# A change to a kernel

A Trainium2 kernel in Tile. Each change is traced through the code before it is run; then its result is given, and at the end why.

## The inputs

From the reference program:

~~~python
kernel_name = 'mk_adj_ffn_d2_adj_256_032f1b'
~~~

The reference program's inputs, by name, type and shape:

~~~text
x: float32 [128, 64, 256]
adj: int32 [128, 64, 64]
L0_gnn_W: float32 [256, 256]
L0_gnn_a: float32 [512, 1]
L0_ffn_router_w: float32 [8, 256]
L0_ffn_w1: float32 [8, 256, 256]
L0_ffn_b1: float32 [8, 256]
L0_ffn_w2: float32 [8, 256, 256]
L0_ffn_b2: float32 [8, 256]
L1_gnn_W: float32 [256, 256]
L1_gnn_a: float32 [512, 1]
L1_ffn_Wg: float32 [256, 8]
L1_ffn_bg: float32 [8]
L1_ffn_bias: float32 [8]
L1_ffn_W1: float32 [8, 256, 512]
L1_ffn_b1: float32 [8, 512]
L1_ffn_W2: float32 [8, 512, 256]
L1_ffn_b2: float32 [8, 256]
~~~

## The kernel

This version passes the check below.

~~~python
from contextlib import ExitStack
import concourse.bass as bass
import concourse.tile as tile
from concourse import mybir
from concourse.masks import make_identity, make_upper_triangular
from concourse._compat import with_exitstack
F32 = mybir.dt.float32
I32 = mybir.dt.int32
AF = mybir.ActivationFunctionType
ALU = mybir.AluOpType
AX = mybir.AxisListType
SP = mybir.EngineType.SP
ORDERED = {SP, mybir.EngineType.PE, mybir.EngineType.DVE, mybir.EngineType.Activation}
P = 128
NG = 64
D = 256
KD = D // P
E = 8
TT = 4
TB = TT * P
NEG_BIG = 9000000000000000.0
LN_EPS = 1e-5
ALPHA = 0.2
SL = 256
ST = SL // P
ROW = [D + 2, D + 4]
META = D
@with_exitstack
def adj_ffn_kernel(
    ctx: ExitStack,
    tc: tile.TileContext,
    x: bass.AP,
    adj: bass.AP,
    gnn_w: list,
    gnn_a: list,
    router: list,
    w1: list,
    b1: list,
    w2: list,
    b2: list,
    bg: bass.AP,
    gbias: bass.AP,
    out: bass.AP,
):
    nc = tc.nc
    N = x.shape[0]
    NT = N // P
    NB = N // TB
    CUT = NB // 2 + 1
    CAP = N + 2 * SL
    SB = 2 * TB // SL
    FIRST = 3
    LAG = 2
    SF = SB * LAG + E - 1
    KS = (2 * LAG + 2) * SB // 2
    HC = [w.shape[2] // P for w in w1]
    O2 = [KD * h * P for h in HC]
    OB2 = [o + h * D for o, h in zip(O2, HC)]
    OB1 = [o + D for o in OB2]
    WC = [o + h for o, h in zip(OB1, HC)]
    const = ctx.enter_context(tc.tile_pool(name="const", bufs=1))
    work = ctx.enter_context(tc.tile_pool(name="work", bufs=3))
    small = ctx.enter_context(tc.tile_pool(name="small", bufs=2))
    slot = ctx.enter_context(tc.tile_pool(name="slot", bufs=2))
    ps_c = ctx.enter_context(tc.tile_pool(name="ps_c", bufs=2, space=bass.MemoryType.PSUM))
    ps_s = ctx.enter_context(tc.tile_pool(name="ps_s", bufs=1, space=bass.MemoryType.PSUM))
    x_t = x.rearrange("(b t p) d -> b p t d", t=TT, p=P)
    adj_t = adj.rearrange("(b t p) j -> b p t j", t=TT, p=P)
    out_t = out.rearrange("(b t p) d -> b p t d", t=TT, p=P)
    def dram(name, shape):
        return nc.dram_tensor(name, shape, F32, kind="Internal").ap()
    lists = [dram(f"lists{l}", (E * CAP + E * SL, ROW[l])) for l in range(2)]
    bcat = [dram(f"bcat{l}", (E, P, D + HC[l])) for l in range(2)]
    mid = dram("mid", (N, D))
    res = [dram(f"res{i}", (2 * N, D)) for i in range(2)]
    mid_t = mid.rearrange("(b t p) d -> b p t d", t=TT, p=P)
    res_t = [r.rearrange("(b t p k) d -> b p t (k d)", t=TT, p=P, k=2) for r in res]
    sums_t = [mid_t, out_t]
    def part(b):
        return int(b >= CUT)
    ctx.enter_context(tc.manual_schedule(engines=ORDERED))
    ident = const.tile([P, P], F32, name="ident")
    make_identity(nc, ident)
    imod = const.tile([P, NG], F32, name="imod")
    nc.gpsimd.tensor_tensor(imod, ident[:, 0:NG], ident[:, NG : 2 * NG], ALU.add)
    same = const.tile([P, P], F32, name="same")
    nc.gpsimd.memset(same, 0.0)
    for g in range(2):
        r = slice(g * NG, (g + 1) * NG)
        nc.gpsimd.memset(same[r, r], 1.0)
    nhalf = const.tile([P, TT], F32, name="nhalf")
    nc.gpsimd.memset(nhalf, -0.5)
    before = const.tile([P, P], F32, name="before")
    make_upper_triangular(nc, before, 1.0, diag=False)
    ones = const.tile([P, P], F32, name="ones")
    nc.gpsimd.memset(ones, 1.0)
    order = const.tile([P, E], F32, name="order")
    eidx = const.tile([P, E + 1], F32, name="eidx")
    start = const.tile([P, E], F32, name="start")
    upto = const.tile([P, E, E], F32, name="upto")
    nc.gpsimd.memset(upto, 0.0)
    for e in range(E):
        nc.gpsimd.memset(order[:, e : e + 1], float(E - e))
        nc.gpsimd.memset(eidx[:, e : e + 1], float(e))
        nc.gpsimd.memset(start[:, e : e + 1], float(e * CAP))
        nc.gpsimd.memset(upto[:, e, 0 : e + 1], 1.0)
    nc.gpsimd.memset(eidx[:, E : E + 1], float(E))
    pad = const.tile([P, ST, ROW[1]], F32, name="pad")
    nc.gpsimd.memset(pad, 0.0)
    nc.gpsimd.memset(pad[:, :, META : META + 1], float(2 * N))
    nc.gpsimd.memset(pad[:, :, META + 1 : META + 2], -1.0)
    pT_bd = [const.tile([P, TT, P], F32, name=f"pT_bd{i}") for i in range(3)]
    for t in pT_bd:
        nc.gpsimd.memset(t, 0.0)
    gw, av = [], []
    def load_gw(l):
        gw.append(const.tile([P, KD, D + 2], F32, name=f"gw{l}"))
        av.append(const.tile([P, KD, 2], F32, name=f"av{l}"))
        nc.sync.dma_start(
            out=gw[l][:, :, 0:D], in_=gnn_w[l].rearrange("(k p) f -> p k f", p=P)
        )
        nc.sync.dma_start(out=av[l], in_=gnn_a[l])
    def make_gw(l):
        wt = work.tile([P, KD, D], F32, tag="xt", name=f"wt{l}", bufs=2)
        for o in range(KD):
            pt = ps_c.tile([P, D], F32, tag="a", name=f"pwt{l}_{o}")
            for k in range(KD):
                nc.tensor.transpose(
                    pt[:, k * P : (k + 1) * P], gw[l][:, k, o * P : (o + 1) * P], ident
                )
            nc.scalar.copy(wt[:, o, :], pt)
        for k in range(KD):
            pa = ps_c.tile([P, 2], F32, tag="a", name=f"pa{l}_{k}")
            for o in range(KD):
                nc.tensor.matmul(
                    pa,
                    lhsT=wt[:, o, k * P : (k + 1) * P],
                    rhs=av[l][:, o, :],
                    start=(o == 0),
                    stop=(o == KD - 1),
                )
            nc.scalar.copy(gw[l][:, k, D : D + 2], pa)
    rw = [const.tile([P, KD, E], F32, name=f"rw{l}") for l in range(2)]
    gb2 = const.tile([P, 2, E], F32, name="gb2")
    def load_router():
        for l in range(2):
            nc.sync.dma_start(out=rw[l], in_=router[l].rearrange("(k p) e -> p k e", p=P))
        nc.sync.dma_start(out=gb2[:, 0, :], in_=bg.partition_broadcast(P))
        nc.sync.dma_start(out=gb2[:, 1, :], in_=gbias.partition_broadcast(P))
    def counted(name, shape, pattern, base, mult):
        ti = work.tile(shape, I32, tag="ee", name=f"{name}_i")
        nc.gpsimd.iota(ti, pattern=pattern, base=base, channel_multiplier=mult)
        t = const.tile(shape, F32, name=name)
        nc.vector.tensor_copy(t, ti)
        return t
    def gather_biases(l):
        tb = work.tile([P, E, D + HC[l]], F32, tag="yb", name=f"tb{l}", bufs=2)
        nc.sync.dma_start(
            out=tb[:, :, 0:D],
            in_=b2[l].rearrange("e d -> (e d)").partition_broadcast(P).rearrange(
                "p (e d) -> p e d", e=E
            ),
        )
        nc.sync.dma_start(out=tb[:, :, D : D + HC[l]], in_=b1[l])
        if l == 0:
            nc.vector.tensor_scalar(tb[:, :, 0:D], tb[:, :, 0:D], -2.0, None, ALU.add)
        return tb
    def put_biases(l, tb):
        nc.sync.dma_start(out=bcat[l].rearrange("e p d -> p e d"), in_=tb)
    def ln_stats(xb, name):
        st = small.tile([P, TT, 6], F32, tag="st", name=f"st_{name}")
        mv = small.tile([P, TT, 2], F32, tag="mv", name=f"mv_{name}", bufs=4)
        for t in range(TT):
            nc.vector.bn_stats(st[:, t, :], xb[:, t, :])
            nc.vector.bn_aggr(mv[:, t, :], st[:, t, :])
        ve = small.tile([P, TT], F32, tag="ve", name=f"ve_{name}")
        nc.vector.tensor_scalar(ve, mv[:, :, 1], LN_EPS, None, ALU.add)
        rs = small.tile([P, TT], F32, tag="rs", name=f"rs_{name}", bufs=4)
        nc.gpsimd.tensor_tensor(rs, ve, nhalf, ALU.pow)
        return mv, rs
    def ln_apply(xb, stats, outs, name):
        mv, rs = stats
        nb = small.tile([P, TT], F32, tag="nb", name=f"nb_{name}", bufs=4)
        nc.vector.scalar_tensor_tensor(nb, mv[:, :, 0], -1.0, rs, ALU.mult, ALU.mult)
        for t in range(TT):
            nc.scalar.activation(
                outs(t), xb[:, t, :], AF.Identity, bias=nb[:, t : t + 1], scale=rs[:, t : t + 1]
            )
        return nb
    def transposed(src, tag, ptag, name, both):
        xt = work.tile([P, KD, TB], F32, tag=tag, name=f"xt_{name}", bufs=2)
        for k in range(KD):
            pt = ps_c.tile([P, TB], F32, tag=ptag, name=f"pt_{name}_{k}")
            for t in range(TT):
                nc.tensor.transpose(
                    pt[:, t * P : (t + 1) * P], src[:, t, k * P : (k + 1) * P], ident
                )
            if k % 2 == 0 and not both:
                nc.vector.tensor_copy(xt[:, k, :], pt)
            else:
                nc.scalar.copy(xt[:, k, :], pt)
        return xt
    def attend(l, b, blk):
        name = f"g{l}_{b}"
        xs, yb, ai = blk["in"]
        if l > 0:
            for t in range(TT):
                for k in range(2):
                    nc.vector.scalar_tensor_tensor(
                        xs[:, t, :],
                        yb[:, t, k * D : (k + 1) * D],
                        cs[:, b * TT + t, k : k + 1],
                        xs[:, t, :],
                        ALU.mult,
                        ALU.add,
                    )
        yield
        stats = ln_stats(xs, name)
        m = work.tile([P, TT, NG], F32, tag="cap", name=f"cap_{name}")
        nc.gpsimd.tensor_scalar(m, ai, 0.0, -NEG_BIG, ALU.is_le, ALU.mult)
        yield
        xn = work.tile([P, TT, D], F32, tag="xn", name=f"xn_{name}", bufs=2)
        ln_apply(xs, stats, lambda t: xn[:, t, :], name)
        yield
        xt = transposed(xn, "xt", "a", name, l == 0 and b < FIRST)
        yield
        wh = work.tile([P, TT, D + 2], F32, tag="wh", name=f"wh_{name}")
        for t in range(TT):
            pw = ps_c.tile([P, D + 2], F32, tag="a", name=f"pw_{name}_{t}")
            for k in range(KD):
                nc.tensor.matmul(
                    pw,
                    lhsT=xt[:, k, t * P : (t + 1) * P],
                    rhs=gw[l][:, k, :],
                    start=(k == 0),
                    stop=(k == KD - 1),
                )
            nc.scalar.copy(wh[:, t, :], pw)
        yield
        sm2 = work.tile([P, TT, NG], F32, tag="sm2", name=f"sm2_{name}")
        nc.vector.tensor_tensor(
            sm2,
            imod.unsqueeze(1).to_broadcast([P, TT, NG]),
            wh[:, :, D + 1 : D + 2].to_broadcast([P, TT, NG]),
            ALU.mult,
        )
        yield
        pe = ps_c.tile([P, TT, NG], F32, tag="a", name=f"pe_{name}")
        nc.tensor.matmul(pe, lhsT=same, rhs=sm2, start=True, stop=False)
        nc.tensor.matmul(
            pe,
            lhsT=ident,
            rhs=wh[:, :, D : D + 1].to_broadcast([P, TT, NG]),
            start=False,
            stop=True,
        )
        ee = work.tile([P, TT, NG], F32, tag="ee", name=f"ee_{name}")
        if l == 1:
            nc.scalar.copy(ee, pe)
            nc.vector.scalar_tensor_tensor(ee, ee, ALPHA, ee, ALU.mult, ALU.max)
            nc.vector.tensor_tensor(ee, ee, m, ALU.add)
        else:
            nc.vector.tensor_tensor(ee, pe, m, ALU.add)
        mx = small.tile([P, TT], F32, tag="emx", name=f"emx_{name}")
        nc.vector.tensor_reduce(mx, ee, AX.X, ALU.max, negate=True)
        sm = small.tile([P, TT], F32, tag="esm", name=f"esm_{name}")
        for t in range(TT):
            nc.scalar.activation(
                ee[:, t, :], ee[:, t, :], AF.Exp, bias=mx[:, t : t + 1],
                accum_out=sm[:, t : t + 1],
            )
        yield
        rc = small.tile([P, TT], F32, tag="erc", name=f"erc_{name}")
        nc.vector.reciprocal(rc, sm)
        nc.vector.tensor_tensor(ee, ee, rc.unsqueeze(2).to_broadcast([P, TT, NG]), ALU.mult)
        yield
        pp = ps_c.tile([NG, TT, P], F32, tag="a", name=f"pp_{name}")
        for t in range(TT):
            nc.tensor.transpose(pp[:, t, :], ee[:, t, :], ident)
        pT = pT_bd[(NB * l + b) % 3]
        nc.vector.tensor_copy(pT[0:NG, :, 0:NG], pp[:, :, 0:NG])
        nc.scalar.copy(pT[NG:P, :, NG:P], pp[:, :, NG:P])
        yield
        po, ex = [], []
        for h in range(TT // 2):
            po.append(ps_c.tile([P, 2, D], F32, tag="a", name=f"po_{name}_{h}"))
            for j in range(2):
                nc.tensor.matmul(
                    po[h][:, j, :],
                    lhsT=pT[:, 2 * h + j, :],
                    rhs=wh[:, 2 * h + j, 0:D],
                    start=True,
                    stop=True,
                )
            ex.append(work.tile([P, 2, D], F32, tag="ex", name=f"ex_{name}_{h}"))
            nc.scalar.activation(ex[h], po[h], AF.Exp)
        yield
        xb = work.tile([P, TT, D], F32, tag="xb", name=f"xb_{name}")
        blk["xb"] = xb
        rs = [slice(2 * h, 2 * h + 2) for h in range(TT // 2)]
        for h, r in enumerate(rs):
            nc.vector.scalar_tensor_tensor(xb[:, r, :], po[h], 0.0, xs[:, r, :], ALU.max, ALU.add)
        yield
        for h, r in enumerate(rs):
            nc.vector.scalar_tensor_tensor(
                xb[:, r, :], ex[h], 1.0, xb[:, r, :], ALU.min, ALU.add
            )
    def largest(lg, name):
        mx = small.tile([P, TT], F32, tag="mx", name=f"mx_{name}", bufs=4)
        nc.vector.tensor_reduce(mx, lg, AX.X, ALU.max)
        eq = small.tile([P, TT, E], F32, tag="eq", name=f"eq_{name}")
        nc.vector.tensor_tensor(
            eq, lg, mx.unsqueeze(2).to_broadcast([P, TT, E]), ALU.is_equal
        )
        nc.vector.tensor_tensor(
            eq, eq, order.unsqueeze(1).to_broadcast([P, TT, E]), ALU.mult
        )
        mo = small.tile([P, TT], F32, tag="mo", name=f"mo_{name}", bufs=4)
        nc.vector.tensor_reduce(mo, eq, AX.X, ALU.max)
        oh = small.tile([P, TT, E], F32, tag="oh", name=f"oh_{name}", bufs=4)
        nc.vector.tensor_tensor(
            oh, eq, mo.unsqueeze(2).to_broadcast([P, TT, E]), ALU.is_equal
        )
        return mx, mo, oh
    cs = const.tile([P, NT, 2], F32, name="cs")
    base = [start, start]
    done = [None, None]
    written = [[], []]
    filled = [[], []]
    summed = []
    def unordered(group, ins, keep=()):
        tc.declare_no_dep(
            ins.ins, group=group, keep=[i.ins for i in keep], reason="different rows"
        )
        tc.add_to_no_dep_group(group, ins.ins)
    def route(l, b, blk):
        name = f"r{l}_{b}"
        xb = blk["xb"]
        stats = ln_stats(xb, name)
        yield
        tn = work.tile([P, TT, ROW[1]], F32, tag="tn", name=f"tn_{name}")
        nb = ln_apply(xb, stats, lambda t: tn[:, t, 0:D], name)
        if l == 0:
            rs1 = small.tile([P, TT], F32, tag="rs1", name=f"rs1_{name}")
            nc.vector.tensor_scalar(rs1, stats[1], 1.0, None, ALU.add)
        yield
        tT = transposed(tn, "tT", "r", name, l == 0 and b < FIRST)
        yield
        pl = ps_c.tile([P, TT, E], F32, tag="r", name=f"pl_{name}")
        for t in range(TT):
            for k in range(KD):
                nc.tensor.matmul(
                    pl[:, t, :],
                    lhsT=tT[:, k, t * P : (t + 1) * P],
                    rhs=rw[l][:, k, :],
                    start=(k == 0),
                    stop=(k == KD - 1),
                )
        lg = small.tile([P, TT, E], F32, tag="lg", name=f"lg_{name}")
        if l == 0:
            nc.vector.tensor_copy(lg, pl)
        else:
            nc.vector.tensor_tensor(lg, pl, gb2[:, 0:1, :].to_broadcast([P, TT, E]), ALU.add)
            nc.vector.tensor_tensor(lg, lg, gb2[:, 1:2, :].to_broadcast([P, TT, E]), ALU.add)
        m1, o1, oh1 = largest(lg, f"{name}a")
        if l == 0:
            for t in range(TT):
                nc.scalar.activation(
                    xb[:, t, :], xb[:, t, :], AF.Identity, bias=nb[:, t : t + 1],
                    scale=rs1[:, t : t + 1],
                )
        ins = nc.gpsimd.dma_start(out=sums_t[l][b], in_=xb)
        if l == 1:
            unordered("sums", ins)
            summed.append(ins)
        yield
        l2 = small.tile([P, TT, E], F32, tag="l2", name=f"l2_{name}")
        nc.vector.scalar_tensor_tensor(l2, oh1, -1e30, lg, ALU.mult, ALU.add)
        m2, o2, oh2 = largest(l2, f"{name}b")
        mm = small.tile([P, TT, E], F32, tag="mm", name=f"mm_{name}")
        nc.vector.tensor_tensor(mm, oh1, oh2, ALU.add)
        q = small.tile([P, TT], F32, tag="q", name=f"q_{name}")
        nc.vector.tensor_tensor(q, m2, m1, ALU.subtract)
        yield
        nc.scalar.activation(q, q, AF.Exp)
        yield
        r = slice(b * TT, (b + 1) * TT)
        c1 = small.tile([P, TT], F32, tag="c1", name=f"c1_{name}")
        nc.vector.tensor_scalar(c1, q, 1.0, None, ALU.add)
        nc.vector.tensor_scalar(
            tn[:, :, META + 1 : META + 2], o1.unsqueeze(2), -1.0, float(E), ALU.mult, ALU.add
        )
        if l == 0:
            nc.vector.tensor_copy(tn[:, :, META : META + 1], token2[:, r].unsqueeze(2))
            w1st, w2nd, less = cs[:, r, 0:1], cs[:, r, 1:2], 0.0
        else:
            nc.vector.tensor_copy(tn[:, :, META : META + 1], token[:, r].unsqueeze(2))
            w1st, w2nd, less = tn[:, :, META + 2 : META + 3], tn[:, :, META + 3 : META + 4], 1.0
        nc.vector.reciprocal(w1st, c1.unsqueeze(2))
        nc.vector.scalar_tensor_tensor(
            w2nd, q.unsqueeze(2), less, w1st, ALU.subtract, ALU.mult
        )
        yield
        pn = ps_c.tile([P, 2, TT * E], F32, tag="r", name=f"pn_{name}")
        mf = mm.rearrange("p t e -> p (t e)")
        nc.tensor.matmul(pn[:, 0, :], lhsT=before, rhs=mf, start=True, stop=True)
        nc.tensor.matmul(pn[:, 1, :], lhsT=ones, rhs=mf, start=True, stop=True)
        at = small.tile([P, TT + 1, E], F32, tag="at", name=f"at_{name}", bufs=3)
        nc.vector.tensor_copy(at[:, 0, :], base[l])
        for t in range(TT):
            nc.vector.tensor_tensor(
                at[:, t + 1, :], at[:, t, :], pn[:, 1, t * E : (t + 1) * E], ALU.add
            )
        base[l] = at[:, TT, :]
        ps = small.tile([P, TT, E], F32, tag="ps", name=f"ps_{name}")
        nc.vector.tensor_tensor(
            ps, pn[:, 0, :].rearrange("p (t e) -> p t e", e=E), at[:, 0:TT, :], ALU.add
        )
        pos = small.tile([P, 2, TT], F32, tag="pos", name=f"pos_{name}")
        for k, oh in enumerate((oh1, oh2)):
            nc.vector.tensor_tensor(oh, oh, ps, ALU.mult)
            nc.vector.tensor_reduce(pos[:, k, :], oh, AX.X, ALU.add)
        ix = small.tile([P, 2, TT], I32, tag="ix", name=f"ix_{name}")
        nc.vector.tensor_copy(ix, pos)
        yield
        wr = []
        for t in range(TT):
            for k in range(2):
                ins = nc.gpsimd.indirect_dma_start(
                    out=lists[l],
                    out_offset=bass.IndirectOffsetOnAxis(ap=ix[:, k, t : t + 1], axis=0),
                    in_=tn[:, t, 0 : ROW[l]],
                    in_offset=None,
                )
                unordered(f"lists{l}", ins, keep=filled[l])
                wr.append(ins)
        written[l].append(wr)
        yield
        if b - (CUT if b >= CUT and l == 0 else 0) >= LAG:
            slots.take(l, b, SB, plan(l, f"p{l}_{b}", SB, False))
        if b == NB - 1 or (l == 0 and b == CUT - 1):
            fill_up(l, b)
            slots.take(l, b, SF, plan(l, f"p{l}_{b}r", SF, True), True)
    def fill_up(l, b):
        bi = small.tile([P, E], I32, tag="bi", name=f"bi{l}_{b}")
        nc.vector.tensor_copy(bi, base[l])
        wr = []
        for e in range(E):
            r = nc.values_load(
                bi[0:1, e : e + 1], engines=[SP], min_val=0, max_val=E * CAP - SL,
                skip_runtime_bounds_check_because="a list ends within its room",
            )
            ins = nc.sync.dma_start(
                out=lists[l][bass.ds(r, SL), :].rearrange("(t p) d -> p t d", p=P),
                in_=pad[:, :, 0 : ROW[l]],
            )
            unordered(f"lists{l}", ins)
            wr.append(ins)
        written[l].append(wr)
        filled[l].extend(wr)
    def plan(l, name, n, last):
        if done[l] is None:
            du = small.tile([P, E + 1], F32, tag="du", name=f"du_{name}", bufs=3)
            nc.vector.tensor_scalar(du, eidx, float(CAP // SL), None, ALU.mult)
            done[l] = du
        lf = small.tile([P, E], F32, tag="lf", name=f"lf_{name}")
        nc.vector.scalar_tensor_tensor(lf, done[l][:, 0:E], -float(SL), base[l], ALU.mult, ALU.add)
        gt = small.tile([P, E, KS], F32, tag="gt", name=f"gt_{name}")
        if not last:
            nc.vector.tensor_scalar(lf, lf, float(SL - 1), None, ALU.subtract)
        nc.vector.tensor_tensor(
            gt,
            lf.unsqueeze(2).to_broadcast([P, E, KS]),
            steps.unsqueeze(1).to_broadcast([P, E, KS]),
            ALU.is_gt,
        )
        ns = small.tile([P, E], F32, tag="ns", name=f"ns_{name}")
        nc.vector.tensor_reduce(ns, gt, AX.X, ALU.add)
        cu = small.tile([P, E, E], F32, tag="cu", name=f"cu_{name}")
        nc.vector.tensor_tensor(cu, upto, ns.unsqueeze(1).to_broadcast([P, E, E]), ALU.mult)
        cum = small.tile([P, E], F32, tag="cum", name=f"cum_{name}")
        nc.vector.tensor_reduce(cum, cu, AX.X, ALU.add)
        ge = small.tile([P, SF, E + 1], F32, tag="ge", name=f"ge_{name}")
        nc.vector.tensor_tensor(
            ge[:, 0:n, 0:E],
            cum.unsqueeze(1).to_broadcast([P, n, E]),
            snum[:, 0:n].unsqueeze(2).to_broadcast([P, n, E]),
            ALU.is_le,
        )
        es = small.tile([P, SF], F32, tag="es", name=f"es_{name}", bufs=5)
        nc.vector.tensor_reduce(es[:, 0:n], ge[:, 0:n, 0:E], AX.X, ALU.add)
        pv = small.tile([P, E + 1], F32, tag="pv", name=f"pv_{name}")
        nc.vector.tensor_tensor(pv[:, 0:E], cum, ns, ALU.subtract)
        nc.vector.tensor_scalar(pv[:, E : E + 1], eidx[:, 0:1], float(SB * LAG), None, ALU.add)
        w = small.tile([P, E + 1], F32, tag="w", name=f"w_{name}")
        nc.vector.tensor_tensor(w, done[l], pv, ALU.subtract)
        nc.vector.tensor_tensor(
            ge[:, 0:n, :],
            eidx.unsqueeze(1).to_broadcast([P, n, E + 1]),
            es[:, 0:n].unsqueeze(2).to_broadcast([P, n, E + 1]),
            ALU.is_equal,
        )
        nc.vector.tensor_tensor(
            ge[:, 0:n, :], ge[:, 0:n, :], w.unsqueeze(1).to_broadcast([P, n, E + 1]), ALU.mult
        )
        us = small.tile([P, SF], F32, tag="us", name=f"us_{name}")
        nc.vector.tensor_reduce(us[:, 0:n], ge[:, 0:n, :], AX.X, ALU.add)
        tab = small.tile([P, 2, SF], I32, tag="tab", name=f"tab_{name}", bufs=5)
        nc.vector.tensor_tensor(tab[:, 0, 0:n], us[:, 0:n], snum[:, 0:n], ALU.add)
        nc.vector.tensor_scalar(tab[:, 1, 0:n], es[:, 0:n], float(E - 1), None, ALU.min)
        if last:
            tk = ns
        else:
            tk = small.tile([P, E], F32, tag="tk", name=f"tk_{name}")
            nc.vector.tensor_scalar(tk, pv[:, 0:E], -1.0, float(n), ALU.mult, ALU.add)
            nc.vector.scalar_tensor_tensor(tk, tk, 0.0, ns, ALU.max, ALU.min)
        du = small.tile([P, E + 1], F32, tag="du", name=f"du2_{name}", bufs=3)
        nc.vector.tensor_copy(du[:, E : E + 1], done[l][:, E : E + 1])
        nc.vector.tensor_tensor(du[:, 0:E], done[l][:, 0:E], tk, ALU.add)
        done[l] = du
        if last:
            at = small.tile([P, E], F32, tag="bu", name=f"bu_{name}")
            nc.vector.tensor_scalar(at, du[:, 0:E], float(SL), None, ALU.mult)
            base[l] = at
        return es, tab, sum(written[l], [])
    def fetch(l, name, s, tab, filled):
        u = nc.values_load(
            tab[0:1, 0, s : s + 1], engines=[SP], min_val=0, max_val=(E * CAP + E * SL) // SL - 1,
            skip_runtime_bounds_check_because="the plan's units are within the lists",
        )
        xg = slot.tile([P, ST, ROW[1]], F32, tag="xg", name=f"xg_{name}", bufs=8)
        ins = nc.sync.dma_start(
            out=xg[:, :, 0 : ROW[l]],
            in_=lists[l][bass.ds(u * SL, SL), :].rearrange("(t p) d -> p t d", p=P),
        )
        unordered(f"lists{l}", ins, keep=filled)
        return xg
    class Slots:
        def __init__(self):
            self.all = []
            self.nf = self.nw = self.nx = self.nh = self.ny = 0
            self.limit = 0
            self.ready = None
            self.last = []
        def take(self, l, b, n, plan, rest=False):
            es, tab, ins = plan
            for s in range(n):
                self.all.append(
                    {"l": l, "s": s, "es": es, "tab": tab, "filled": ins,
                     "part": part(b), "sums": list(summed), "rest": rest}
                )
        def fetch(self):
            self.limit = self.nf
            while self.nf < min(len(self.all), self.ny + 8):
                sl = self.all[self.nf]
                sl["xg"] = fetch(sl["l"], f"s{self.nf}", sl["s"], sl["tab"], sl["filled"])
                self.nf += 1
        def weights(self):
            k = self.nw
            self.nw += 1
            sl = self.all[k]
            l = sl["l"]
            e = nc.values_load(
                sl["tab"][0:1, 1, sl["s"] : sl["s"] + 1], engines=[SP], min_val=0, max_val=E - 1,
                skip_runtime_bounds_check_because="the plan's experts are below E",
            )
            wc = slot.tile([P, WC[l]], F32, tag="wc", name=f"wc_s{k}", bufs=4)
            nc.sync.dma_start(
                out=wc[:, 0 : O2[l]].rearrange("p (k f) -> p k f", k=KD),
                in_=w1[l][bass.ds(e, 1), :, :].rearrange("o (k p) f -> p (o k) f", p=P),
            )
            nc.sync.dma_start(
                out=wc[:, O2[l] : OB2[l]].rearrange("p (k f) -> p k f", k=HC[l]),
                in_=w2[l][bass.ds(e, 1), :, :].rearrange("o (k p) f -> p (o k) f", p=P),
            )
            nc.sync.dma_start(
                out=wc[:, OB2[l] : WC[l]],
                in_=bcat[l][bass.ds(e, 1), :, :].rearrange("o p f -> (o p) f"),
            )
            sl["wc"] = wc
        def ahead(self):
            while self.nw < min(self.ny + 4, len(self.all)):
                self.weights()
        def x(self):
            k = self.nx
            if k == min(self.limit, self.nf) or k > self.nh:
                return
            self.nx += 1
            sl = self.all[k]
            self.ahead()
            xg = sl["xg"]
            px = ps_s.tile([P, KD, SL], F32, tag="px", name=f"px_s{k}")
            for c in range(KD):
                for t in range(ST):
                    nc.tensor.transpose(
                        px[:, c, t * P : (t + 1) * P], xg[:, t, c * P : (c + 1) * P], ident
                    )
            xT = slot.tile([P, KD, SL], F32, tag="xT", name=f"xT_s{k}")
            nc.vector.tensor_copy(xT, px)
            to = slot.tile([P, ST], I32, tag="to", name=f"to_s{k}", bufs=8)
            other = xg[:, :, META + 1], sl["es"][:, sl["s"] : sl["s"] + 1]
            if sl["l"] == 0:
                nc.vector.scalar_tensor_tensor(
                    to, *other, xg[:, :, META], ALU.not_equal, ALU.add
                )
            else:
                if sl["rest"]:
                    free = slot.tile([P, ST], F32, tag="free", name=f"free_s{k}")
                    nc.vector.tensor_tensor(free, xg[:, :, META], place, ALU.subtract)
                    le = slot.tile([P, ST, SL], F32, tag="le", name=f"le_s{k}", bufs=1)
                    for t in range(ST):
                        nc.vector.tensor_scalar(
                            le[:, t, :], places, free[:, t : t + 1], None, ALU.is_ge
                        )
                    sl["le"] = le
                else:
                    nc.vector.tensor_copy(to, xg[:, :, META])
                cf = slot.tile([P, ST], F32, tag="cf", name=f"cf_s{k}", bufs=6)
                nc.vector.scalar_tensor_tensor(
                    cf, *other, xg[:, :, META + 3], ALU.not_equal, ALU.mult
                )
                nc.vector.tensor_tensor(cf, cf, xg[:, :, META + 2], ALU.add)
                sl["cf"] = cf
            sl["xT"], sl["to"] = xT, to
        def spare(self, k):
            sl = self.all[k]
            at = sl["xg"][:, :, META]
            le = sl["le"]
            pu = ps_c.tile([P, ST], F32, tag="r", name=f"pu_s{k}")
            for u in range(ST):
                for t in range(ST):
                    nc.tensor.matmul(
                        pu[:, u : u + 1],
                        lhsT=le[:, t, u * P : (u + 1) * P],
                        rhs=ones[:, 0:1],
                        start=(t == 0),
                        stop=(t == ST - 1),
                    )
            ix = slot.tile([P, ST], F32, tag="ix", name=f"ix_s{k}")
            nc.vector.scalar_tensor_tensor(ix, place, -2.0 * N, pu, ALU.add, ALU.add)
            nc.vector.scalar_tensor_tensor(ix, at, 2.0 * N, ix, ALU.is_equal, ALU.mult)
            nc.vector.tensor_tensor(sl["to"], ix, at, ALU.add)
        def h(self):
            k = self.nh
            self.weighted()
            if k == self.nx or k == self.ny + 2:
                return
            self.nh += 1
            sl = self.all[k]
            l = sl["l"]
            wc, xT = sl["wc"], sl["xT"]
            hT = slot.tile([P, HC[l], SL], F32, tag="hT", name=f"hT_s{k}")
            for f in range(0, HC[l], 2):
                ph = ps_s.tile([P, 2, SL], F32, tag="ph", name=f"ph_s{k}_{f}", bufs=2)
                for j in range(2):
                    for c in range(KD):
                        o = c * HC[l] * P + (f + j) * P
                        nc.tensor.matmul(
                            ph[:, j, :],
                            lhsT=wc[:, o : o + P],
                            rhs=xT[:, c, :],
                            start=(c == 0),
                            stop=(c == KD - 1),
                        )
                for j in range(2):
                    nc.scalar.activation(
                        hT[:, f + j, :], ph[:, j, :], AF.Gelu if l == 0 else AF.Relu,
                        bias=wc[:, OB1[l] + f + j : OB1[l] + f + j + 1],
                    )
            sl["hT"] = hT
            if l == 1 and sl["rest"]:
                self.spare(k)
        def y(self):
            k = self.ny
            self.weighted()
            if k == self.nh:
                return
            self.ny += 1
            sl = self.all[k]
            l = sl["l"]
            wc, hT = sl["wc"], sl["hT"]
            py = ps_s.tile([P, ST, D], F32, tag="py", name=f"py_s{k}")
            for t in range(ST):
                for f in range(HC[l]):
                    nc.tensor.matmul(
                        py[:, t, :],
                        lhsT=hT[:, f, t * P : (t + 1) * P],
                        rhs=wc[:, O2[l] + f * D : O2[l] + (f + 1) * D],
                        start=(f == 0),
                        stop=(f == HC[l] - 1),
                    )
            ys = slot.tile([P, ST, D], F32, tag="ys", name=f"ys_s{k}", bufs=4)
            nc.vector.tensor_tensor(
                ys, py, wc[:, OB2[l] : OB1[l]].unsqueeze(1).to_broadcast([P, ST, D]), ALU.add
            )
            sl["ys"] = ys
            for t in range(ST):
                if l == 0:
                    ins = nc.gpsimd.indirect_dma_start(
                        out=res[sl["part"]],
                        out_offset=self.row(sl, t),
                        in_=ys[:, t, :],
                        in_offset=None,
                        bounds_check=2 * N - 1,
                        oob_is_err=False,
                    )
                    unordered(f"res{sl['part']}", ins)
            if l == 1:
                self.ready = k
            self.ahead()
        def row(self, sl, t):
            return bass.IndirectOffsetOnAxis(ap=sl["to"][:, t : t + 1], axis=0)
        def weighted(self):
            k = self.ready
            if k is None:
                return
            self.ready = None
            sl = self.all[k]
            ys, cf = sl["ys"], sl["cf"]
            now = []
            for t in range(ST):
                nc.scalar.activation(
                    ys[:, t, :], ys[:, t, :], AF.Identity, scale=cf[:, t : t + 1]
                )
                ins = nc.gpsimd.indirect_dma_start(
                    out=out,
                    out_offset=self.row(sl, t),
                    in_=ys[:, t, :],
                    in_offset=None,
                    compute_op=ALU.add,
                )
                unordered("sums", ins, keep=self.last + sl["sums"])
                now.append(ins)
            self.last = now
    def load_block(l, b, first=None):
        tag, bufs = ("yb", 2) if l == 0 and b == FIRST else ("xs", 3)
        xs = work.tile([P, TT, D], F32, tag=tag, name=f"xs{l}_{b}", bufs=bufs)
        yb = None
        nc.sync.dma_start(out=xs, in_=(mid_t if l else x_t)[b])
        if first:
            first()
        if l:
            yb = work.tile([P, TT, 2 * D], F32, tag="yb", name=f"yb{l}_{b}", bufs=2)
            nc.sync.dma_start(out=yb, in_=res_t[part(b)][b])
        ai = work.tile([P, TT, NG], I32, tag="adj", name=f"adj{l}_{b}")
        nc.sync.dma_start(out=ai, in_=adj_t[b])
        return xs, yb, ai
    def rest_of_lists(l):
        for e in range(E):
            r = E * CAP + e * SL
            nc.sync.dma_start(
                out=lists[l][r : r + SL, :].rearrange("(t p) d -> p t d", p=P),
                in_=pad[:, :, 0 : ROW[l]],
            )
    slots = Slots()
    blks = [{"l": l, "b": b} for l in range(2) for b in range(NB)]
    def there(i):
        return 0 <= i < len(blks) and blks[i]
    def load(i, first=None):
        if there(i):
            k = blks[i]
            if k["l"]:
                assert all(s["l"] or s["part"] != part(k["b"]) for s in slots.all[slots.ny :])
            k["in"] = load_block(k["l"], k["b"], first)
            k["a"] = attend(k["l"], k["b"], k)
    def a(i, n=1):
        if there(i):
            for _ in range(n):
                next(blks[i]["a"], None)
    def r(i, n=1):
        if there(i):
            k = blks[i]
            if "r" not in k:
                k["r"] = route(k["l"], k["b"], k)
            for _ in range(n):
                next(k["r"], None)
    h, y, x = slots.h, slots.y, slots.x
    load(0, lambda: load_gw(0))
    load(1)
    load(2)
    load_router()
    load(FIRST)
    a(0, 2)
    make_gw(0)
    a(0)
    a(1, 2)
    token2 = counted("token2", [P, NT], [[2 * P, NT]], 0, 2)
    token = counted("token", [P, NT], [[P, NT]], 0, 1)
    place = counted("place", [P, ST], [[P, ST]], 0, 1)
    att = lambda b: [(a, b)] * 9 + [(a, b, 2), (a, b)]
    chains = [
        (0, att(0)[3:] + [(r, 0)] * 10),
        (1, att(1)[2:] + [(r, 1)] * 10),
        (2, att(2) + [(r, 2)] * 9),
        (8, att(3) + [(r, 3)] * 2),
        (12, [(a, 4)] * 3),
    ]
    turn = 0
    while any(c for _, c in chains):
        for first, chain in chains:
            if turn >= first and chain:
                stage, *what = chain.pop(0)
                stage(*what)
        if turn == 2:
            places = counted("places", [P, SL], [[1, SL]], 0, 0)
            steps = counted("steps", [P, KS], [[SL, KS]], 0, 0)
            snum = counted("snum", [P, SF], [[1, SF]], 0, 0)
            tb = gather_biases(0)
        if turn == 5:
            put_biases(0, tb)
            load_gw(1)
            tb = gather_biases(1)
            put_biases(1, tb)
        if turn in (6, 8):
            load(4 + (turn - 6) // 2)
        if turn == 11:
            make_gw(1)
            for l in range(2):
                rest_of_lists(l)
        turn += 1
    r(2)
    slots.fetch()
    slots.ahead()
    for t in range(FIRST, len(blks)):
        n = t + 1
        more = slots.nf - slots.ny > SB or len(slots.all) - slots.ny > SB
        if t + 3 != NB:
            load(t + 3)
        a(n)
        h()
        x()
        a(n)
        r(t - 1)
        a(n)
        h()
        r(t)
        slots.fetch()
        if more:
            x()
        a(n)
        r(t)
        if t + 2 != NB:
            a(t + 2)
        y()
        a(n)
        (h if more else x)()
        r(t)
        a(n)
        y()
        a(t + 2, 1 + (t + 2 == NB))
        if more:
            x()
        a(n)
        r(t)
        h()
        a(n)
        if more:
            y()
        x()
        a(n)
        h()
        r(n)
        y()
        a(t + 2)
        r(t)
        r(t)
        y()
        slots.fetch()
        x()
        r(n)
        r(t)
        if t + 3 == NB:
            load(t + 3)
    r(len(blks) - 1)
    slots.fetch()
    h()
    x()
    while slots.ny < len(slots.all):
        h()
        x()
        y()
        slots.fetch()
    slots.weighted()
def kernel(**inputs):
    import numpy as _np
    import concourse.bacc as _bacc
    from concourse.bass_utils import run_bass_kernel_spmd as _run
    a = {n: _np.ascontiguousarray(v) for n, v in inputs.items()}
    def laid(v):
        return _np.ascontiguousarray(v)
    def scores(v):
        return laid(v.reshape(2, KD, P).transpose(2, 1, 0))
    def hidden(v):
        return laid(v.reshape(E, -1, P).transpose(2, 0, 1))
    nc = _bacc.Bacc("TRN2", target_bir_lowering=False, num_devices=1)
    arrays = {}
    def given(name, v):
        arrays[f"in_{name}_dram"] = v
        return nc.dram_tensor(
            f"in_{name}_dram", v.shape, mybir.dt.from_np(v.dtype), kind="ExternalInput"
        ).ap()
    n, g, d = a["x"].shape
    args = [
        given("x", a["x"].reshape(n * g, d)),
        given("adj", a["adj"].reshape(n * g, g)),
        [given(f"gnn_w{l}", a[f"L{l}_gnn_W"]) for l in range(2)],
        [given(f"gnn_a{l}", scores(a[f"L{l}_gnn_a"])) for l in range(2)],
        [given("router0", laid(a["L0_ffn_router_w"].T)), given("router1", a["L1_ffn_Wg"])],
        [given("w1_0", a["L0_ffn_w1"]), given("w1_1", a["L1_ffn_W1"])],
        [given("b1_0", hidden(a["L0_ffn_b1"])), given("b1_1", hidden(a["L1_ffn_b1"]))],
        [given("w2_0", a["L0_ffn_w2"]), given("w2_1", a["L1_ffn_W2"])],
        [given("b2_0", a["L0_ffn_b2"]), given("b2_1", a["L1_ffn_b2"])],
        given("bg", a["L1_ffn_bg"]),
        given("bias", a["L1_ffn_bias"]),
    ]
    out = nc.dram_tensor("out_dram", (n * g, d), F32, kind="ExternalOutput").ap()
    with tile.TileContext(nc) as tc:
        adj_ffn_kernel(tc, *args, out)
    r = _run(nc, [arrays], core_ids=[0])
    return r.results[0]["out_dram"].reshape(n, g, d)
~~~

## The check

Each version is built for the chip and then run in the instruction-level simulator with its race detector on. The run must end, and the outputs must be finite and agree with the reference within bounds. A version can fail by a data race, a semaphore race, a deadlock, NaN or inf, wrong values, a read of memory that it has not written, or a refusal by the build. The simulator fills memory that was never written with NaN and refuses most reads of bytes that still belong to an earlier tile. Tile gives a tile its slot at its first write; tiles of one tag take their slots in the order in which the code first writes them, while other ready work may be reordered; a deadlock over slots is found when the kernel is built.

## Change 1, to the kernel above

~~~diff
--- before.py
+++ after.py
@@ -75,7 +75,6 @@
     res = [dram(f"res{i}", (2 * N, D)) for i in range(2)]
     mid_t = mid.rearrange("(b t p) d -> b p t d", t=TT, p=P)
     res_t = [r.rearrange("(b t p k) d -> b p t (k d)", t=TT, p=P, k=2) for r in res]
-    sums_t = [mid_t, out_t]
     def part(b):
         return int(b >= CUT)
     ctx.enter_context(tc.manual_schedule(engines=ORDERED))
@@ -88,6 +87,8 @@
     for g in range(2):
         r = slice(g * NG, (g + 1) * NG)
         nc.gpsimd.memset(same[r, r], 1.0)
+    mean = const.tile([P, P], F32, name="mean")
+    nc.gpsimd.memset(mean, 1.0 / D)
     nhalf = const.tile([P, TT], F32, name="nhalf")
     nc.gpsimd.memset(nhalf, -0.5)
     before = const.tile([P, P], F32, name="before")
@@ -120,6 +121,12 @@
             out=gw[l][:, :, 0:D], in_=gnn_w[l].rearrange("(k p) f -> p k f", p=P)
         )
         nc.sync.dma_start(out=av[l], in_=gnn_a[l])
+    def centred(w, n, name):
+        pm = ps_c.tile([P, n], F32, tag="a", name=f"pm_{name}")
+        for k in range(KD):
+            nc.tensor.matmul(pm, lhsT=mean, rhs=w[:, k, :], start=(k == 0), stop=(k == KD - 1))
+        for k in range(KD):
+            nc.vector.tensor_tensor(w[:, k, :], w[:, k, :], pm, ALU.subtract)
     def make_gw(l):
         wt = work.tile([P, KD, D], F32, tag="xt", name=f"wt{l}", bufs=2)
         for o in range(KD):
@@ -140,6 +147,7 @@
                     stop=(o == KD - 1),
                 )
             nc.scalar.copy(gw[l][:, k, D : D + 2], pa)
+        centred(gw[l], D + 2, f"gw{l}")
     rw = [const.tile([P, KD, E], F32, name=f"rw{l}") for l in range(2)]
     gb2 = const.tile([P, 2, E], F32, name="gb2")
     def load_router():
@@ -169,18 +177,18 @@
         nc.sync.dma_start(out=bcat[l].rearrange("e p d -> p e d"), in_=tb)
     def ln_stats(xb, name):
         st = small.tile([P, TT, 6], F32, tag="st", name=f"st_{name}")
-        mv = small.tile([P, TT, 2], F32, tag="mv", name=f"mv_{name}", bufs=4)
+        mv = small.tile([P, TT, 2], F32, tag="mv", name=f"mv_{name}", bufs=6)
         for t in range(TT):
             nc.vector.bn_stats(st[:, t, :], xb[:, t, :])
             nc.vector.bn_aggr(mv[:, t, :], st[:, t, :])
         ve = small.tile([P, TT], F32, tag="ve", name=f"ve_{name}")
         nc.vector.tensor_scalar(ve, mv[:, :, 1], LN_EPS, None, ALU.add)
-        rs = small.tile([P, TT], F32, tag="rs", name=f"rs_{name}", bufs=4)
+        rs = small.tile([P, TT], F32, tag="rs", name=f"rs_{name}", bufs=6)
         nc.gpsimd.tensor_tensor(rs, ve, nhalf, ALU.pow)
         return mv, rs
     def ln_apply(xb, stats, outs, name):
         mv, rs = stats
-        nb = small.tile([P, TT], F32, tag="nb", name=f"nb_{name}", bufs=4)
+        nb = small.tile([P, TT], F32, tag="nb", name=f"nb_{name}", bufs=6)
         nc.vector.scalar_tensor_tensor(nb, mv[:, :, 0], -1.0, rs, ALU.mult, ALU.mult)
         for t in range(TT):
             nc.scalar.activation(
@@ -219,10 +227,7 @@
         m = work.tile([P, TT, NG], F32, tag="cap", name=f"cap_{name}")
         nc.gpsimd.tensor_scalar(m, ai, 0.0, -NEG_BIG, ALU.is_le, ALU.mult)
         yield
-        xn = work.tile([P, TT, D], F32, tag="xn", name=f"xn_{name}", bufs=2)
-        ln_apply(xs, stats, lambda t: xn[:, t, :], name)
-        yield
-        xt = transposed(xn, "xt", "a", name, l == 0 and b < FIRST)
+        xt = transposed(xs, "xt", "a", name, l == 0 and b < FIRST)
         yield
         wh = work.tile([P, TT, D + 2], F32, tag="wh", name=f"wh_{name}")
         for t in range(TT):
@@ -235,7 +240,7 @@
                     start=(k == 0),
                     stop=(k == KD - 1),
                 )
-            nc.scalar.copy(wh[:, t, :], pw)
+            nc.scalar.activation(wh[:, t, :], pw, AF.Identity, scale=stats[1][:, t : t + 1])
         yield
         sm2 = work.tile([P, TT, NG], F32, tag="sm2", name=f"sm2_{name}")
         nc.vector.tensor_tensor(
@@ -338,13 +343,7 @@
         xb = blk["xb"]
         stats = ln_stats(xb, name)
         yield
-        tn = work.tile([P, TT, ROW[1]], F32, tag="tn", name=f"tn_{name}")
-        nb = ln_apply(xb, stats, lambda t: tn[:, t, 0:D], name)
-        if l == 0:
-            rs1 = small.tile([P, TT], F32, tag="rs1", name=f"rs1_{name}")
-            nc.vector.tensor_scalar(rs1, stats[1], 1.0, None, ALU.add)
-        yield
-        tT = transposed(tn, "tT", "r", name, l == 0 and b < FIRST)
+        tT = transposed(xb, "tT", "r", name, l == 0 and b < FIRST)
         yield
         pl = ps_c.tile([P, TT, E], F32, tag="r", name=f"pl_{name}")
         for t in range(TT):
@@ -357,20 +356,19 @@
                     stop=(k == KD - 1),
                 )
         lg = small.tile([P, TT, E], F32, tag="lg", name=f"lg_{name}")
-        if l == 0:
-            nc.vector.tensor_copy(lg, pl)
-        else:
-            nc.vector.tensor_tensor(lg, pl, gb2[:, 0:1, :].to_broadcast([P, TT, E]), ALU.add)
-            nc.vector.tensor_tensor(lg, lg, gb2[:, 1:2, :].to_broadcast([P, TT, E]), ALU.add)
+        nc.vector.tensor_tensor(
+            lg, pl, stats[1].unsqueeze(2).to_broadcast([P, TT, E]), ALU.mult
+        )
+        for i in range(2 * l):
+            nc.vector.tensor_tensor(
+                lg, lg, gb2[:, i : i + 1, :].to_broadcast([P, TT, E]), ALU.add
+            )
         m1, o1, oh1 = largest(lg, f"{name}a")
-        if l == 0:
-            for t in range(TT):
-                nc.scalar.activation(
-                    xb[:, t, :], xb[:, t, :], AF.Identity, bias=nb[:, t : t + 1],
-                    scale=rs1[:, t : t + 1],
-                )
-        ins = nc.gpsimd.dma_start(out=sums_t[l][b], in_=xb)
+        yield
+        tn = work.tile([P, TT, ROW[1]], F32, tag="tn", name=f"tn_{name}")
+        nb = ln_apply(xb, stats, lambda t: tn[:, t, 0:D], name)
         if l == 1:
+            ins = nc.gpsimd.dma_start(out=out_t[b], in_=xb)
             unordered("sums", ins)
             summed.append(ins)
         yield
@@ -383,6 +381,16 @@
         nc.vector.tensor_tensor(q, m2, m1, ALU.subtract)
         yield
         nc.scalar.activation(q, q, AF.Exp)
+        yield
+        if l == 0:
+            rs1 = small.tile([P, TT], F32, tag="rs1", name=f"rs1_{name}")
+            nc.vector.tensor_scalar(rs1, stats[1], 1.0, None, ALU.add)
+            for t in range(TT):
+                nc.scalar.activation(
+                    xb[:, t, :], xb[:, t, :], AF.Identity, bias=nb[:, t : t + 1],
+                    scale=rs1[:, t : t + 1],
+                )
+            nc.gpsimd.dma_start(out=mid_t[b], in_=xb)
         yield
         r = slice(b * TT, (b + 1) * TT)
         c1 = small.tile([P, TT], F32, tag="c1", name=f"c1_{name}")
@@ -780,20 +788,21 @@
     load(2)
     load_router()
     load(FIRST)
-    a(0, 2)
+    a(0, 3)
     make_gw(0)
-    a(0)
-    a(1, 2)
+    centred(rw[0], E, "rw0")
+    a(1, 3)
     token2 = counted("token2", [P, NT], [[2 * P, NT]], 0, 2)
     token = counted("token", [P, NT], [[P, NT]], 0, 1)
     place = counted("place", [P, ST], [[P, ST]], 0, 1)
-    att = lambda b: [(a, b)] * 9 + [(a, b, 2), (a, b)]
+    att = lambda b: [(a, b, 2)] + [(a, b)] * 6 + [(a, b, 2), (a, b)]
+    rou = lambda b: [(r, b, 2), (r, b, 2)] + [(r, b)] * 6
     chains = [
-        (0, att(0)[3:] + [(r, 0)] * 10),
-        (1, att(1)[2:] + [(r, 1)] * 10),
-        (2, att(2) + [(r, 2)] * 9),
-        (8, att(3) + [(r, 3)] * 2),
-        (12, [(a, 4)] * 3),
+        (0, att(0)[2:] + rou(0)),
+        (2, att(1)[2:] + rou(1)),
+        (2, att(2) + rou(2)),
+        (8, att(3) + [(r, 3)]),
+        (12, [(a, 4, 2)]),
     ]
     turn = 0
     while any(c for _, c in chains):
@@ -815,6 +824,7 @@
             load(4 + (turn - 6) // 2)
         if turn == 11:
             make_gw(1)
+            centred(rw[1], E, "rw1")
             for l in range(2):
                 rest_of_lists(l)
         turn += 1
@@ -839,6 +849,7 @@
             x()
         a(n)
         r(t)
+        r(t)
         if t + 2 != NB:
             a(t + 2)
         y()
@@ -860,14 +871,13 @@
         a(n)
         h()
         r(n)
+        r(t)
         y()
-        a(t + 2)
         r(t)
         r(t)
         y()
         slots.fetch()
         x()
-        r(n)
         r(t)
         if t + 3 == NB:
             load(t + 3)
~~~

### Trace

1. The diff, in order.
   - `sums_t` goes. `mean` [128,128] is added, filled with 1/256.
   - `centred` is added (PSUM tag "a"), and `make_gw` ends with it.
   - `mv`, `rs` and `nb` go from 4 to 6 bufs.
   - `attend` drops `xn`, transposes `xs`, and scales `pw` by `stats[1]` into `wh`.
   - `route` transposes `xb`, scales the logits, forms `tn` after the first `largest`, and moves the layer-0 rewrite of `xb` and its store to `mid` behind the Exp.
   - The prologue chains are regrouped with `att` and `rou`, and block 1's chain starts at turn 2 instead of 1.
   - The main loop gains two `r(t)` and loses one `a(t+2)` and one `r(n)`.

2. Is the algebra right? `centred` sums `mean`.T @ w[:, k, :] over k = 0, 1. Each output row is the column mean over 256 rows, which DVE subtracts from both halves. Then rs·(x @ (W − mean)) equals rs·((x − mean x) @ W). The score columns D:D+2 are written before `centred(gw[l], ...)` and are centred with the rest. `wt` was built from the raw weights, as needed. `rw[0]` is centred before any `r(0)`, and `rw[1]` at turn 11, before layer 1. The values hold.

3. Are the new operands legal? `pm` is 258·4 = 1032 bytes, within one 2 KiB bank. The subtraction has one PSUM input and one SBUF input on VectorE, and the Trainium skill's PSUM page allows one tensor input from PSUM. `mean` is written by a Pool memset before its first matmul, under the same name. The scaled ACTIVATE from PSUM takes a [P,1] scale. No refusal arises here.

4. Do the stage counts match? `attend` now has 11 stages, A0 to A10: A1 stats, A2 transpose, A3 `wh`, A5 `ee`, A7 `pT`, A8 `po`, A9 and A10 `xb`. `att` gives 2+6+2+1 = 11. The loop gives 2 as t+2 plus 9 as n = 11. `route` has 11 stages: R0 stats, R1 transpose, R2 logits and the first `largest`, R3 `tn`, R4 the second `largest`, R5 Exp, R6 the layer-0 rewrite, R7 weights, R8 positions, R9 scatters, R10 `take`. `rou` gives 2+2+6 = 10, R0 to R9. The loop gives 1+9+1 = 11. `r(2)` before the loop reaches R10, and blocks 0 and 1 have nothing to take at R10. The counts close.

5. Is tag "xt" (2 bufs) safe before the chains? `a(0, 3)` holds one slot until A3 of block 0. `wt0` takes the other and is free after the `pa` matmuls. `xt_g0_1` from `a(1, 3)` can take that one. Allocation is from a free pool, so the slot still held for block 0 does not block it. Block 2 writes "xt" at turn 3, after A3 of block 0 (turn 0) and of block 1 (turn 2). Closed.

6. The chain turns, by hand.
   - Chain 0: `att(0)[2:]` has 7 entries. A3 to A7 at turns 0–4, A8 and A9 at 5, A10 at 6. Then R0/R1 at 7, R2/R3 at 8, R4 at 9, R5 at 10, R6 at 11, R7 at 12, R8 at 13, R9 at 14.
   - Chain 1 starts at turn 2 with 7 entries, turns 2–8. R0/R1 at 9, R2/R3 at 10, R4 at 11, R8 at 15.
   - Chain 2 starts at turn 2 with 9 entries, turns 2–10. R0/R1 at 11, R2/R3 at 12, R4 at 13, R8 at 17.
   - Chain 3 starts at 8: A8/A9 at 15, A10 at 16, R0 at 17.

7. Which work tiles live longer now? `xb` (3 bufs) is first written at turns 5, 7, 9 and 15, and block 0 lets go at R6, turn 11, before 15. `tn` (3 bufs) is written at 8, 10, 12 and then in the loop. `wh` (3 bufs) is written at 0, 2, 4, 10, and block 0 ends at 5. `xs4` is loaded at turn 6, after A9 of block 0 at 5. All fit.

8. Do the small tags fit? `lg` (2): written at 8, 10, 12, last read at R4 at 9, 11, 13. `mm` (2): written at 9, 11, 13; block 0's last read is R8 at turn 13, and chain 0 is traced before chain 2 in that turn. `q` (2): written at 9, 11, 13, block 0 done at 12. These close. `mo` (4) also fits, since the second one of each block is dead once `oh` is formed.

9. Does `oh` fit? `largest` still says `tag="oh", ... bufs=4`, and is called at R2 and R4. Both results live to R8: `for k, oh in enumerate((oh1, oh2))` with `nc.vector.tensor_tensor(oh, oh, ps, ALU.mult)` and the reduce. First writes: block 0 at turns 8 and 9, block 1 at turns 10 and 11. That fills four slots. Block 2's first `largest` is at turn 12. The earliest release is R8 of block 0 at turn 13. The fifth tile thus asks for a slot one turn before any is given back.

10. Could other ready work free it? The write of the fifth tile is `nc.vector.tensor_tensor(oh, eq, mo..., ALU.is_equal)`, and the releasing reads in R8 are also on `nc.vector`. `ORDERED` contains `mybir.EngineType.DVE`, and `tc.manual_schedule(engines=ORDERED)` holds that engine to code order. So the write waits for a release whose DVE instructions stand behind it. The 6 bufs given to `mv`, `rs` and `nb` do not touch this tag.

11. Did the earlier chains meet this? With 8 attend entries left, block 0 had its first `largest` at turn 11, its second at 12 and its positions at 15. Block 1 wrote at 13 and 14. Block 2's first `largest` came at 8+8 = 16, after 15. The old spacing fitted four slots, and the new one misses by one turn.

12. The main loop, briefly: R2 to R8 of block t lie within one iteration, so at most two `oh` tiles live there. `po` is held between the seventh and eighth `a(n)`, where only R5 and `h()` run, neither using tag "a". Layer 1's `out` store is still appended to `summed` before its block's `take`.

13. Weighed up: values, operands and loop counts hold. The prologue's fifth `oh` tile forms a slot cycle on the ordered DVE stream, certain on every schedule that keeps that order, and met when the kernel is built. A deadlock is forecast.

Verdict before the run: it deadlocks (chance of passing: 5 in 100).

### Result

The version deadlocked.

~~~text
DeadlockException: Deadlock detected!
Tile oh_r0_2a_789 (needed by I-790, InstTensorTensor from kernel.py::326) is waiting for a slot of tag 'oh' of pool 'small' (bufs=4); all of that tag's slots are held by oh_r0_0a_517, oh_r0_0b_564, oh_r0_1a_642, oh_r0_1b_686.
If the tiles on a line above must be live at the same time, raise bufs= for their tag or give some of them another tag.
  line 927, in kernel: with tile.TileContext(nc) as tc:
~~~

## Trying a fix

Steps 9 and 10 already found this fault. `oh_r0_2a` is the fifth tile, asked for at turn 12 by a DVE instruction; its four named holders, `oh_r0_0a` to `oh_r0_1b`, wait for R8, which starts at turn 13 behind it. The tag needs a fifth slot; six gives three blocks a pair each.

~~~diff
--- before.py
+++ after.py
@@ -323,5 +323,5 @@
         mo = small.tile([P, TT], F32, tag="mo", name=f"mo_{name}", bufs=4)
         nc.vector.tensor_reduce(mo, eq, AX.X, ALU.max)
-        oh = small.tile([P, TT, E], F32, tag="oh", name=f"oh_{name}", bufs=4)
+        oh = small.tile([P, TT, E], F32, tag="oh", name=f"oh_{name}", bufs=6)
         nc.vector.tensor_tensor(
             oh, eq, mo.unsqueeze(2).to_broadcast([P, TT, E]), ALU.is_equal
~~~

Six slots hold both masks of blocks 0, 1 and 2, and block 3 asks only in the main loop, after R8 of all three. The two added slots cost 256 bytes per partition, while the change removed the `xn` tiles. `mo`, `mm`, `q`, `tn` and `xb` fit by the turns counted. What remains is a later slot cycle or a race that this deadlock hid, which looks unlikely. Chance of passing: 88 in 100.

The patched version passed the check.

The pass confirms that the slot cycle was the only fault the check finds in this version. The patch cures it: the fifth tile gets a slot of its own, and the whole change is kept for 256 more bytes per partition. `mo` and `mx` ran with their four slots. Whether five slots for "oh" would do was not run, and the patched version was not run on a chip.

## Why change 1 failed

The rule that decides the case comes from the code: DVE is in `ORDERED`, so a tile's first write on `nc.vector` cannot be served by a release whose DVE reads stand behind it. Before the change the same `bufs=4` was enough, because the old chains put block 0's positions at turn 15, ahead of block 2's first `largest` at turn 16.

On a chip. The build stops while the instructions are being ordered, so no program exists and nothing reaches a chip.

The trace in hindsight. The forecast was right. Steps 9 and 10 decided it, and step 11's old turns, 15 and 16, also recount correctly. The sum "8+8" that step 11 writes for the 16 does not follow the old chain, though. That chain starts at turn 2, has 11 attend entries, and runs three route stages before the first `largest`, so the turn is 2+11+3 = 16.

The patched version keeps the algebra, operands, stage counts and loop order of steps 2 to 7 and 12, and its pass settles those for the check. It also leaves `mo` at `bufs=4`, so the claim in step 8 that this tag fits in four slots was run and held.

To carry over. When prologue chains are regrouped or shifted under an ordered engine, recount for every tag in the stages, including unedited ones such as "oh", the turn of each first write beyond `bufs` against the earliest last read among the tiles that then hold the slots, and within one turn compare the code order. The slot that comes free first need not be the oldest tile's, as the second `mo` of a block shows.
